# A change to a kernel

A Trainium2 kernel in raw Bass. Each change is traced through the code before it is run; then its result is given, and at the end why.

## The inputs

From the reference program:

~~~python
kernel_name = 'mk_gnn_ffn_d1_gnn_r8_cb85c2'
~~~

The reference program's inputs, by name, type and shape:

~~~text
x: float32 [384, 1024]
src: int32 [6144]
dst: int32 [6144]
edge_type_5: int32 [6144]
L0_gnn_edge_type_weights: float32 [4]
L0_gnn_wq: float32 [1024, 1024]
L0_gnn_bq: float32 [1024]
L0_gnn_wk: float32 [1024, 1024]
L0_gnn_bk: float32 [1024]
L0_gnn_wv: float32 [1024, 1024]
L0_gnn_bv: float32 [1024]
L0_gnn_wiq: float32 [1024, 1024]
L0_gnn_biq: float32 [1024]
L0_gnn_wik: float32 [1024, 1024]
L0_gnn_bik: float32 [1024]
L0_gnn_wiv: float32 [1024, 1024]
L0_gnn_biv: float32 [1024]
L0_gnn_wo: float32 [1024, 1024]
L0_gnn_bo: float32 [1024]
L0_ffn_q_w: float32 [1024, 1024]
L0_ffn_k_w: float32 [1024, 1024]
L0_ffn_v_w: float32 [64, 1024, 128]
L0_ffn_o_w: float32 [64, 128, 1024]
L0_ffn_sel_v_w: float32 [64, 1024]
L0_ffn_sel_o_w: float32 [64, 1024]
L0_ffn_route_scale: float32 [1]
~~~

## The kernel

This version passes the check below. Parts that the changes do not touch are left out, as marked.

~~~python
import concourse.bass as bass
from concourse import mybir
from contextlib import ExitStack
P = 128
N = 384
NT = N // P
D = 1024
KT = D // P
HALF = D // 2
EDGES = 6144
CHUNKS = EDGES // P
GD = 64
PAIRS = D // P
# ... lines 14 to 20 left out
RING = 3
BLOCKS = NT * NT - 1
U_VAL = 3 * PAIRS
U_WO = U_VAL + 3 * PAIRS
BEFORE_TURNS = 5
U_HEAD = U_WO + 8
SLOTS = 8
SLOT_TILES = SLOTS * P
LANE = 32
DIRECT = SLOTS
COPIES = 15
COPY_BUFS = 10
EXPERTS = 24
def value_block(i):
    return U_VAL + i + (2 if i == 7 else 0)
def pair_unit(pair, which):
    return U_VAL + (8 if pair else 7) + 2 * pair + which
VALUE_UNITS = [value_block(i) for i in range(8)]
def ring_order():
    yield "v", 0, 0
    yield "router",
    yield "v", 0, 1
    for h in range(FH):
        yield "q", h
        yield "k", h
        for i in range(0 if h else 2, 8):
            yield "v", h, i
    for i in range(8):
        yield "d", i
def laid_out():
    yield "q", 0
    yield "k", 0
    for h in range(FH):
        for i in range(8):
            yield "v", h, i
        if h:
            for i in range(8):
                yield "o", h - 1, i % 4 * 2 + i // 4
        if h < FH - 1:
            yield "q", h + 1
            yield "k", h + 1
    for i in range(8):
        yield "d", i
PLACE = {name: U_HEAD + 1 + n for n, name in enumerate(laid_out())}
UNITS = U_HEAD + 1 + len(PLACE)
R = {name: U_HEAD + n for n, name in enumerate(ring_order())}
PLACE["router",] = U_HEAD
U_ROUTER = R["router",]
assert U_HEAD % RING == 2 and U_ROUTER == U_HEAD + 1
# ... lines 70 to 75 stand in the diff
RB = 6
LB = 5
VF = ((2, 3, 4), (0, 1, 2))
SF = TF = (5, 6, 7)
YF = ((3, 4), (5, 6))
OF_LAST = ((7, 5, 6), (0, 3, 4))
STAGES = SLOTS
SOLO = 3
PIECE = CHUNKS // PAIRS
REPEATED = 2.0 ** 20
def q_bank(h):
    return 3 if h == 1 else 1
def k_bank(h):
    return 1 if h == 1 else 7
def context_bank(h):
    return 2 if h else 0
def turned_bank(h):
    return 0 if h else 1
def act_rows(n):
    return n // SLOTS * (SLOTS + SOLO) + n % SLOTS + min(n % SLOTS, SOLO)
def dve_rows(n):
    return n // SLOTS * (SLOTS - SOLO) + max(n % SLOTS - SOLO, 0)
def landed(h):
    return 16 * h
def dve_copies(h, r):
    return 8 * h + r + 1
def act_copies(h, r):
    return 7 * h + min(r + 1, 7)
class Tally:
    def __init__(self, sem):
        self.sem, self.n, self.turns = sem, 0, 0
    def add(self, instruction):
        instruction.then_inc(self.sem, 1)
        self.n += 1
    def value(self):
        return self.turns + self.n
    def enter(self, turn, per_turn):
        self.start, self.per_turn = self.n, per_turn
        self.turns = turn * per_turn
    def leave(self, turns):
        assert self.n - self.start == self.per_turn, (self.n - self.start, self.per_turn)
        self.n, self.turns = self.start + self.per_turn * turns, 0
def gnn_switch_kernel(nc, x_in, units, biases, bo, edge_type_weights, route_scale, edge_cols, src_row, dst_row, out):
    fp32, f32r, bf16 = mybir.dt.float32, mybir.dt.float32r, mybir.dt.bfloat16
    fp16, int32 = mybir.dt.float16, mybir.dt.int32
    ALU, ACT, AX = mybir.AluOpType, mybir.ActivationFunctionType, mybir.AxisListType.X
    ctx = ExitStack()
    with ctx:
# ... lines 124 to 136 left out
        oT_hi, oT_lo = hT_hi, hT_lo
# ... lines 138 to 162 left out
        S = scratch[:, 0:6 * N].rearrange("p (t n) -> p t n", t=6)
        pT = scratch[:, 3072:5376].rearrange("p (a m n) -> p a m n", a=2, m=NT)
# ... lines 165 to 178 left out
        bias = sb("bias", [P, 6, KT], fp32)
# ... lines 180 to 217 left out
        bank = [psum(f"bank{i}", 512) for i in range(3)]
# ... lines 219 to 228 left out
        hi_ready, unit_used = sem("hi_ready"), sem("unit_used")
# ... lines 230 to 248 left out
        scores_done, max_ready, exp_done, norm_done = (sem("scores_done"), sem("max_ready"), sem("exp_done"),
                                                       sem("norm_done"))
        probs_T, pT_done = sem("probs_T"), sem("pT_done")
# ... lines 252 to 283 left out
        def by_halves(tile, banks_of):
            return tile.rearrange("p (b g n) -> p b g n", g=2, n=GD)[:, 0:BLOCKS, banks_of, :]
# ... lines 286 to 296 left out
        def _(sp):
# ... lines 298 to 323 left out
            with sp.Fori(2, U_VAL // RING) as turn:
                for s in range(RING):
                    sp.wait_ge(lo_ready[s], turn)
                    sp.dma_start(w_raw[:, s, :], units[turn * RING + s]).then_inc(raw_landed[s], 16)
            def load_values(i):
# ... lines 329 to 331 left out
                first = U_VAL + 12 * (i // 4) + 2
                blocks = units[first:first + 10:3].rearrange("o p (k n) -> p k o n", k=KT)
                for kk in range(2):
                    sp.dma_start(w_raw[:, s, kk * HALF:(kk + 1) * HALF].rearrange("p (o n) -> p o n", o=4),
                                 blocks[:, i % 4 * 2 + kk, :, :]).then_inc((raw_landed, raw_second)[kk][s], 16)
# ... lines 337 to 352 left out
            for pair in range(2, PAIRS):
                for which in range(2):
                    load_pair(pair, which)
            with sp.Fori(U_WO // RING, U_HEAD // RING) as turn:
                for s in range(RING):
                    sp.wait_ge(lo_ready[s], turn)
                    sp.dma_start(w_raw[:, s, :], units[turn * RING + s]).then_inc(raw_landed[s], 16)
# ... lines 360 to 405 left out
            def load_sums(n):
# ... lines 407 to 409 left out
                dst = x[:, n, :] if n < NT else y_rows[n - NT]
                sp.dma_start(dst, sums_dram[n * P:(n + 1) * P, :]).then_inc(sums_landed[n % NT], 16)
# ... lines 412 to 425 left out
        def _(pool):
# ... lines 427 to 431 left out
            def rstds_of(turn, first, end):
                for t in range(first, end):
                    n = turn * NT + t + 1
# ... lines 435 to 470 left out
            for j in range(PAIRS):
# ... lines 472 to 488 left out
            with pool.Fori(U_VAL // RING + 2, U_HEAD // RING) as turn:
                for s in range(RING):
                    make_lo(turn * RING + s, s)
            make_lo(U_WO + 6, 0)
# ... lines 493 to 559 left out
        def _(act):
# ... lines 561 to 564 left out
            for dst, src in ((etw[:], edge_type_weights.partition_broadcast(P)), (bias[:], biases),
                             (rs[:], route_scale.partition_broadcast(P))):
                act.dma_start(dst, src).then_inc(consts_landed, 16)
            def hi_at(base, step, per):
                first, turn = base
                u = first + step
                s = u % RING
                landed = 16 * (u // RING + 1)
                act.wait_ge(raw_landed[s], turn * (16 * per // RING) + landed)
                act.wait_ge(unit_used, turn * per + (u - (RING - 1)))
                act.activation(w_hi[:, s, :], w_raw[:, s, :], ACT.Copy).then_inc(hi_ready, 1)
            def hi_fixed(u, fresh=False):
# ... lines 577 to 580 left out
                if not fresh:
                    act.wait_ge(unit_used, u - (RING - 1))
                act.activation(w_hi[:, s, :], w_raw[:, s, :], ACT.Copy).then_inc(hi_ready, 1)
            def normalise(turn, t):
                act.wait_ge(shift_ready, turn * NT + t + 1)
                act.activation(normed[:, t, :], x[:, t, :], ACT.Identity, scale=rstd[:, t:t + 1],
                               bias=shift[:, t:t + 1]).then_inc(normed_ready, 1)
            def first_hT_hi(t, f):
                act.wait_ge(normed_T, 2 * t + f + 1)
                act.activation(whole_to(hT_hi, t, f), whole_from(t, f), ACT.Copy).then_inc(hT_hi_done, 1)
            def hT_his(t):
                for f in range(2):
                    n = 2 * t + f
                    act.wait_ge(normed_T, LN_STEPS + n + 1)
                    act.activation(hT_hi[:, :, t * P + f * GD:t * P + (f + 1) * GD], from_bank(LN_BANKS[n]),
                                   ACT.Copy).then_inc(hT_hi_done, 1)
            def load_rows(piece_words):
                act.dma_start(rows[:, 0, :], src_row[piece_words].partition_broadcast(P)).then_inc(rows_landed, 16)
                act.dma_start(rows[:, 1, :], dst_row[piece_words].partition_broadcast(P)).then_inc(rows_landed, 16)
            normalise(0, 0)
            first_hT_hi(0, 0)
            first_hT_hi(0, 1)
            hi_fixed(0, fresh=True)
            for t in range(1, NT):
                for f in range(2):
                    first_hT_hi(t, f)
            hi_fixed(1, fresh=True)
            act.wait_ge(consts_landed, 16 * 3)
            act.activation(etw_abs[:], etw[:], ACT.Abs).then_inc(etw_abs_ready, 1)
            act.wait_ge(etw_abs_ready, 1)
            act.activation(w8[:], etw_abs[:], ACT.Exp, scale=-1.0).then_inc(etw_exp, 1)
            act.wait_ge(etw_exp, 1)
            act.activation(etw_abs[:], w8[:], ACT.Ln, bias=1.0).then_inc(etw_log, 1)
            hi_fixed(2, fresh=True)
            def qkv_hi_of(j, i, dst):
                act.wait_ge(unit_used, j * 3 + i + 1)
                act.activation(dst[:, j, :], bank[i][:, 0:N], ACT.Identity,
                               bias=bias[:, i, bass.ds(j, 1)]).then_inc(qkv_hi_done, 1)
            with act.Fori(0, PAIRS - 1) as j:
                act.wait_ge(keys_made, j + 1)
                load_rows(j + 1)
                for i, dst in enumerate((qT_hi, kT_hi, vT_hi)):
                    qkv_hi_of(j, i, dst)
                    hi_at((0, j), i + 3, 3)
            act.wait_ge(keys_made, PAIRS)
            load_rows(PAIRS)
            for i, dst in enumerate((qT_hi, kT_hi, vT_hi)):
                qkv_hi_of(PAIRS - 1, i, dst)
                hi_fixed(U_VAL + i)
            def q2_hi_of(pair):
                act.wait_ge(unit_used, pair_unit(pair, 0) + 1)
                act.activation(q2_hi[:], bank[6][:, 0:N], ACT.Identity, bias=bias[:, 3, pair:pair + 1]).then_inc(q2_hi_done, 1)
# ... lines 633 to 643 stand in the diff
                                   ACT.Copy).then_inc(pT_done, 1)
            def exp_of(pair, head):
                act.wait_ge(max_ready, pair * 2 + head + 1)
                for t in range(NT):
                    c = NT * head + t
                    act.activation(S[:, c, :], S[:, c, :], ACT.Exp, bias=neg_mx[:, c:c + 1],
                                   accum_out=row_sum[:, c:c + 1]).then_inc(exp_done, 1)
            def oT_hi_of(pair, at=6):
                act.wait_ge(pair_out, pair + 1)
                act.activation(oT_hi[:, pair, :], bank[at][:, 0:N], ACT.Identity,
                               bias=bias[:, 5, pair:pair + 1]).then_inc(oT_hi_done, 1)
            hi_fixed(U_VAL + 3)
            hi_fixed(U_VAL + 4)
            act.wait_ge(bo_added, PAIRS)
            act.wait_ge(edges_landed, 16 * CHUNKS)
            act.dma_start(mask8[:], mask_dram.rearrange("(t p n) k -> p t (n k)", t=NT, p=P)).then_inc(mask_landed, 16)
            for u in range(U_VAL + 5, pair_unit(1, 0)):
                hi_fixed(u)
            q2_hi_of(0)
            hi_fixed(pair_unit(1, 0))
            k2_hi_of(0)
            hi_fixed(pair_unit(1, 1))
            exp_of(0, 0)
            exp_of(0, 1)
            for j in range(1, PAIRS):
                q2_hi_of(j)
                hi_fixed(pair_unit(j, 0) + 2)
                hi_fixed(pair_unit(j, 1) + 2)
                pT_of(j - 1, 0)
                pT_of(j - 1, 1)
                k2_hi_of(j)
                oT_hi_of(j - 1)
# ... lines 676 to 686 stand in the diff
            hT_his(0)
            hi_fixed(U_HEAD)
            normalise(1, 1)
            hi_fixed(R["v", 0, 1])
            hT_his(1)
            hi_fixed(U_ROUTER)
            normalise(1, 2)
            hT_his(2)
            hi_fixed(R["q", 0])
            act.wait_ge(unit_used, U_ROUTER + 1)
            act.activation(route[:, 0].rearrange("p g e -> p (g e)"), bank[RF][:, 0:N], ACT.Exp,
                           scale=-1.0).then_inc(router_exp, 1)
            hi_fixed(R["k", 0])
            def f_hi_of(dst, b, done, need):
                act.wait_ge(unit_used, need)
                act.activation(dst[:], bank[b][:, 0:N], ACT.Copy).then_inc(done, 1)
            def f_exp_of(head):
                if head > 1:
                    act.wait_ge(y_landed[0], landed(head - 1))
                for t in range(NT):
                    act.wait_ge(f_max, head * NT + t + 1)
                    act.activation(F[:, t, :], bank[SF[t]][:, 0:N], ACT.Exp, bias=neg_mx[:, t:t + 1],
                                   scale=FFN_SCALE, accum_out=row_sum[:, t:t + 1]).then_inc(f_exp, 1)
            def fv_hi_of(head):
                act.wait_ge(v_gated, head * 6 + 6)
                act.activation(v2_hi[:], v_sum, ACT.Copy).then_inc(fv_hi_done, 1)
            def f_pT_hi_of(head, banks=TF):
                for g in range(2):
                    act.wait_ge(f_probs_T, head * NT + g + 1)
                    act.activation(by_halves(pT_hi[:].rearrange("p m n -> p (m n)"), g), from_bank(banks[g]),
                                   ACT.Copy).then_inc(f_pT_hi, 1)
                act.wait_ge(f_probs_T, head * NT + NT)
                act.activation(pT_hi[:, NT - 1, N - P:N], bank[banks[2]][:, 0:P], ACT.Copy).then_inc(f_pT_hi, 1)
            def context_of(head):
                act.wait_ge(f_context, head + 1)
                act.activation(context, bank[context_bank(head)][:, 0:N], ACT.Copy).then_inc(context_ready, 1)
            def hi_ring(*name):
                r = R[name]
                s = r % RING
                act.wait_ge(raw_landed[s], 16 * (r // RING + 1))
                act.wait_ge(unit_used, r - (RING - 1))
                act.activation(w_hi[:, s, :], w_raw[:, s, :], ACT.Copy).then_inc(hi_ready, 1)
            copy_register = [act.alloc_register(f"act_copy{n}") for n in range(COPIES // 2)]
            copy_value = [None] * (COPIES // 2)
            def copy_experts(h):
                act.wait_ge(experts_known, 3)
                act.load(copy_register, over_at[0:1, h, 16:16 + COPIES // 2])
# ... lines 734 to 736 left out
            def copy_out(h, m):
# ... lines 738 to 743 left out
                act.activation(copied[:, m % COPY_BUFS, :], late[:, bass.ds(copy_value[m // 2], D)],
                               ACT.Copy).then_inc(copied_act, 1)
# ... lines 746 to 749 left out
            def gcT_of(h):
                act.wait_ge(slots_T, 2 * h + 1)
                act.activation(by_halves(gcT[:].rearrange("p a n -> p (a n)"), 0),
                               turned(0).rearrange("p (b n) -> p b n", n=GD), ACT.Copy).then_inc(gcT_act, 1)
            def y_out(h, i, f):
# ... lines 755 to 761 left out
                act.activation(stage(i)[:, f * HALF:(f + 1) * HALF], bank[YF[i % 2][f]][:],
                               ACT.Copy).then_inc(y_act, 1)
            def gc_hi_of(e):
                act.wait_ge(gated_T, e + 1)
                act.activation(hT_hi[:, e, :], bank[1 + e % 2][:, 0:N], ACT.Copy).then_inc(gc_hi_done, 1)
# ... lines 767 to 824 left out
        def _(dve):
# ... lines 826 to 872 left out
            def make_lo(turn, s):
                dve.wait_ge(hi_ready, turn * RING + (s + 1))
# ... lines 875 to 877 left out
            def qkv_lo_of(j, i, dst, hi):
                dve.wait_ge(qkv_hi_done, j * 3 + i + 1)
                dve.scalar_tensor_tensor(dst[:, j, :], bank[i][:, 0:N], bias[:, i, bass.ds(j, 1)],
# ... lines 881 to 885 left out
            def repeats(j, first, end):
                dve.wait_ge(keys_made, j + 1)
                for c in range(first, end):
# ... lines 889 to 925 left out
            with dve.Fori(1, PAIRS) as j:
# ... lines 927 to 937 left out
            step.leave(PAIRS - 1)
            make_lo(PAIRS, 2)
            def split_lo(dst, src, hi, b, done):
                if b is None:
                    dve.tensor_tensor(dst, src, hi.bitcast(fp32), ALU.subtract).then_inc(done, 1)
                else:
                    dve.scalar_tensor_tensor(dst, src, b, hi.bitcast(fp32), ALU.add, ALU.subtract).then_inc(done, 1)
# ... lines 945 to 955 left out
                                  ALU.mult).then_inc(max_ready, 1)
            def norm_of(pair, head):
                cs = slice(NT * head, NT * head + NT)
                dve.wait_ge(exp_done, pair * 6 + NT * head + NT)
                step.add(dve.reciprocal(inv_sum[:, cs], row_sum[:, cs]))
                settled()
                for c in range(NT * head, NT * head + NT):
                    dve.tensor_scalar(S[:, c, :], S[:, c, :], inv_sum[:, c:c + 1], None,
                                      ALU.mult).then_inc(norm_done, 1)
            def values_of(g, t):
                if t < NT - 1:
                    dve.wait_ge(value_tile, (NT - 1) * g + t + 1)
                else:
                    dve.wait_ge(unit_used, value_block(4 * g + 3) + 1)
                dve.tensor_copy(values[g][:, t, :], bank[VALUE_BANKS[g][t]][:, 0:HALF]).then_inc(values_done, 1)
            def last_pT_of(pair):
                dve.wait_ge(probs_T, pair * 6 + 6)
                dve.tensor_copy(by_halves(pT[:, 1].rearrange("p m n -> p (m n)"), 1),
                                from_bank(NT + 1)).then_inc(pT_done, 1)
            def q2_lo_of(pair, b):
                dve.wait_ge(q2_hi_done, pair + 1)
                split_lo(q2_lo[:], bank[6][:, 0:N], q2_hi[:], b, q2_lo_done)
            def k2_lo_of(pair, b):
                dve.wait_ge(k2_hi_done, pair + 1)
                split_lo(k2_lo[:], bank[7][:, 0:N], k2_hi[:], b, k2_lo_done)
            def oT_lo_of(pair, at, b, src=6):
                dve.wait_ge(oT_hi_done, pair + 1)
                split_lo(oT_lo[:, at, :], bank[src][:, 0:N], oT_hi[:, at, :], b, oT_lo_done)
            dve.wait_ge(rows_landed, 32 * (PAIRS + 1))
            for t in range(NT):
                values_of(0, t)
            q2_lo_of(0, bias[:, 3, 0:1])
            k2_lo_of(0, bias[:, 4, 0:1])
            for t in range(NT):
                values_of(1, t)
            max_of(0, 0)
            max_of(0, 1)
            norm_of(0, 0)
            norm_of(0, 1)
            with dve.Fori(1, PAIRS) as j:
                step.enter(j - 1, 14)
                q2_lo_of(j, bias[:, 3, bass.ds(j, 1)])
                last_pT_of(j - 1)
                k2_lo_of(j, bias[:, 4, bass.ds(j, 1)])
                oT_lo_of(j - 1, j - 1, bias[:, 5, bass.ds(j - 1, 1)])
                max_of(j, 0)
                max_of(j, 1)
# ... lines 1003 to 1009 stand in the diff
            dve.wait_ge(unit_used, U_WO + 4)
            for t in range(NT):
                add_gnn(0, t)
            dve.wait_ge(out_added, NT)
            for t in range(NT):
                layer_stats(t, 0)
            make_lo((U_WO + 7) // RING, 1)
            for t in range(NT):
                if t < NT - 1:
                    dve.wait_ge(tile_done, t + 1)
                else:
                    dve.wait_ge(unit_used, U_WO + 8)
                add_gnn(1, t)
                dve.wait_ge(out_added, NT + t + 1)
                layer_stats(t, 1)
                layer_moments(t)
                if t == 1:
                    hT_los(0)
                    make_lo(U_HEAD // RING, U_HEAD % RING)
            for t in range(1, NT):
                hT_los(t)
                if t == 1:
                    dve.wait_ge(hi_ready, U_ROUTER + 1)
                    dve.tensor_tensor(w_lo[:, 1, :], w_raw[:, 1, :], w_hi[:, 1, :].bitcast(fp32),
                                      ALU.subtract).then_inc(lo_ready[1], 1)
            G = NT * GROUPS
            pick1, rest, pick2 = (route[:, a] for a in (2, 3, 4))
            top1, top2, rank = (best[:, a, :] for a in range(3))
            def spread(a):
                return a.unsqueeze(2).to_broadcast([P, G, FE])
            def in_bank(b, first, wide):
                return bank[b][:, first:first + wide]
            def grouped(a):
                return a.rearrange("p (g e) -> p g e", e=FE)
            ranked, left = grouped(in_bank(RB, 0, N)), grouped(in_bank(LB, 0, N))
            second, total = in_bank(LB, N, G), in_bank(LB, N + G, G)
            scale1, scale2 = in_bank(RB, N, G), in_bank(RB, N + G, G)
            dve.wait_ge(router_back, 1)
            step.add(dve.tensor_scalar(in_bank(RB, 0, N), in_bank(RB, 0, N), 1.0, None, ALU.add))
            settled()
            step.add(dve.reciprocal(left, ranked))
            settled()
            for top, pick in ((top1, pick1), (top2, pick2)):
                step.add(dve.tensor_reduce(top, left, AX, ALU.max))
                settled()
                step.add(dve.tensor_tensor(ranked, left, spread(top), ALU.is_equal))
# ... lines 1056 to 1061 left out
                if pick is pick2:
                    step.add(dve.tensor_reduce(second, left, AX, ALU.max))
                settled()
                if pick is pick1:
# ... lines 1066 to 1194 left out
            def f_lo_of(dst, hi, b, hi_done, lo_done, head):
                dve.wait_ge(hi_done, head + 1)
                split_lo(dst[:], bank[b][:, 0:N], hi[:], None, lo_done)
            def gate_copy(head):
                step.add(dve.tensor_copy(v_gate[:], gates[:, :, bass.ds(head * FE, FE)]))
            def gate_values(head, g, need):
                dve.wait_ge(unit_used, need)
# ... lines 1202 to 1234 left out
            def f_pT_lo_of(head, banks=TF):
                hi, lo = (tile[:].rearrange("p m n -> p (m n)") for tile in (pT_hi, pT_lo))
                for g in range(2):
                    dve.wait_ge(f_pT_hi, head * NT + g + 1)
                    split_lo(by_halves(lo, g), from_bank(banks[g]), by_halves(hi, g), None, f_pT_lo)
                dve.wait_ge(f_pT_hi, head * NT + NT)
                split_lo(pT_lo[:, NT - 1, N - P:N], bank[banks[2]][:, 0:P], pT_hi[:, NT - 1, N - P:N], None, f_pT_lo)
# ... lines 1242 to 1308 left out
            def add_out_tile(f, t, banks):
                dve.tensor_tensor(x[:, t, f * HALF:(f + 1) * HALF], bank[banks[t]][:, 0:HALF],
                                  x[:, t, f * HALF:(f + 1) * HALF], ALU.add).then_inc(out_added, 1)
            def add_out(f, need, banks):
                dve.wait_ge(unit_used, need)
                for t in range(NT):
                    add_out_tile(f, t, banks)
# ... lines 1316 to 1377 left out
                    dve.wait_ge(gated_T, e - 1)
                c = (GROUPS - 1) * FE + e
                dve.tensor_tensor(gated[:, e % 2, :].rearrange("p (t d) -> p t d", t=NT),
                                  bank[turned_bank(FH - 1)][:, 0:N].rearrange("p (t d) -> p t d", t=NT),
                                  gates[:, :, c:c + 1].to_broadcast([P, NT, P]), ALU.mult).then_inc(gated_ready, 1)
            def gc_lo_of(e):
                dve.wait_ge(gc_hi_done, e + 1)
                split_lo(hT_lo[:, e, :], bank[1 + e % 2][:, 0:N], hT_hi[:, e, :], None, gc_lo_done)
            def add_sums(t):
                dve.wait_ge(sums_landed[t], 32)
                dve.tensor_tensor(x[:, t, :], x[:, t, :], y_rows[t], ALU.add).then_inc(sums_added, 1)
            gate_context(0)
            y_out(FH - 2, SLOTS - 3)
            gate_context(1)
            lo_of("d", 2)
            y_out(FH - 2, SLOTS - 2)
            gc_lo_of(0)
            y_out(FH - 2, SLOTS - 1)
            gate_context(2)
            for e in range(1, FE):
                gc_lo_of(e)
                if e + 2 < FE:
                    gate_context(e + 2)
            for t in range(NT):
                add_sums(t)
            dve.wait_ge(sums_added, NT)
            add_out(0, R["d", 3] + 1, OF_LAST[0])
            for t in range(NT):
                if t < NT - 1:
                    dve.wait_ge(tile_done, NT - 1 + t + 1)
                else:
                    dve.wait_ge(unit_used, R["d", 7] + 1)
                add_out_tile(1, t, OF_LAST[1])
        @block.tensor
        def _(pe):
            def three(dst, a_hi, a_lo, b_hi, b_lo, first, last):
                pe.matmul(dst, a_hi, b_hi, start=first, stop=False)
                pe.matmul(dst, a_hi, b_lo, start=False, stop=False)
                return pe.matmul(dst, a_lo, b_hi, start=False, stop=last)
            def unit_ready(turns, u):
                pe.wait_ge(lo_ready[u % RING], turns + (u // RING + 1))
                return u % RING
            def column_unit(turns, u, dst, b_hi, b_lo, blocks=range(KT)):
                s = unit_ready(turns, u) if blocks[0] == 0 else u % RING
                for k in blocks:
                    c = slice(k * P, (k + 1) * P)
                    last = three(dst[:, 0:N], w_hi[:, s, c], w_lo[:, s, c], b_hi[:, k, :], b_lo[:, k, :], k == 0,
# ... lines 1425 to 1433 stand in the diff
                    for t in range(NT):
                        tok = slice(t * P, (t + 1) * P)
                        k = 2 * i + kk
                        if third and t == 2 and k == 0:
# ... lines 1438 to 1445 stand in the diff
                    tok = slice(t * P, (t + 1) * P)
                    for kk in range(2):
                        c = slice(kk * HALF, (kk + 1) * HALF)
                        k = 6 + kk
                        last = three(bank[banks[t]][:, 0:HALF], a_hi[:, k, tok], a_lo[:, k, tok], w_hi[:, s, c],
                                     w_lo[:, s, c], False, k == KT - 1)
                    last.then_inc(unit_used if t == NT - 1 else tile_done, 1)
            def turn(dst, src):
                return pe.transpose(dst, src, ident[:])
            def turn_by_halves(banks, blocks, done):
                for i, block in enumerate(blocks):
                    for g in range(2):
                        rows = slice(g * GD, (g + 1) * GD)
                        last = pe.transpose(banks[g][:, i * GD:(i + 1) * GD], block[rows, :], ident[rows, rows])
                        if i == len(blocks) - 1:
                            last.then_inc(done, 1)
            def keep_warm(times):
                for _ in range(times):
                    pe.matmul(bank[1][:, 0:P], ident[:], ident[:], start=True, stop=True)
            def first_normed_turns(t):
                if t:
                    pe.wait_ge(last_normed, t)
                else:
                    pe.wait_ge(normed_ready, 1)
                for f in range(2):
                    for k in range(4):
                        last = turn(bank[FIRST_BANKS[2 * t + f]][:, k * P:(k + 1) * P],
                                    normed[:, t, (4 * f + k) * P:(4 * f + k + 1) * P])
                    last.then_inc(normed_T, 1)
            def normed_turns(t):
                pe.wait_ge(normed_ready, 1 + t + 1)
                turn_by_halves((bank[LN_BANKS[2 * t]], bank[LN_BANKS[2 * t + 1]]),
                               [normed[:, t, k * P:(k + 1) * P] for k in range(KT)], normed_T)
            pe.wait_ge(pool_consts, 2)
            keep_warm(14)
            first_normed_turns(0)
            keep_warm(6)
            first_normed_turns(1)
            first_normed_turns(2)
            keep_warm(1)
            pe.wait_ge(hi_ready, 1)
            for k in range(KT):
                if k % 4 == 0:
                    pe.wait_ge(hT_hi_done, LN_STEPS - 1 + k // 4)
                pe.matmul(bank[0][:, 0:N], w_hi[:, 0, k * P:(k + 1) * P], hT_hi[:, k, :], start=k == 0, stop=False)
            unit_ready(0, 0)
            for k in range(KT):
                pe.matmul(bank[0][:, 0:N], w_lo[:, 0, k * P:(k + 1) * P], hT_hi[:, k, :], start=False, stop=False)
            for k in range(KT):
                if k % 4 == 0:
                    pe.wait_ge(hT_lo_done, LN_STEPS - 1 + k // 4)
                last = pe.matmul(bank[0][:, 0:N], w_hi[:, 0, k * P:(k + 1) * P], hT_lo[:, k, :], start=False,
                                 stop=k == KT - 1)
            last.then_inc(unit_used, 1)
            for i in range(1, 3):
                column_unit(0, i, bank[i], hT_hi, hT_lo)
            with pe.Fori(1, PAIRS) as j:
                for i in range(3):
                    pe.wait_ge(qkv_lo_done, j * 3 + (i - 2))
                    column_unit(j, i, bank[i], hT_hi, hT_lo)
            def scores_of(pair, emptied=None):
                pe.wait_ge(q2_lo_done, pair + 1)
                pe.wait_ge(k2_lo_done, pair + 1)
                for t in range(NT):
                    if emptied:
                        pe.wait_ge(emptied, NT + t + 1)
                    tok = slice(t * P, (t + 1) * P)
                    for n, (a, b) in enumerate(((q2_hi, k2_hi), (q2_hi, k2_lo), (q2_lo, k2_hi))):
                        for head in range(2):
                            p = slice(GD * head, GD * head + GD)
                            last = pe.matmul(bank[NT * head + t][:, 0:N], a[p, tok], b[p, :], start=n == 0,
                                             stop=n == 2)
                            if n == 2:
# ... lines 1519 to 1529 stand in the diff
                pe.wait_ge(pT_done, pair * 6 + 6)
                if pair:
                    pe.wait_ge(oT_lo_done, pair)
                pe.wait_ge(q2_lo_done, min(pair + 2, PAIRS))
                for m in range(NT):
                    for head in range(2):
                        d = pair % 4 * P + GD * head
                        last = pe.matmul(bank[at][GD * head:GD * head + GD, 0:N], values[pair // 4][:, m, d:d + GD],
                                         pT[:, head, m, :], start=m == 0, stop=m == NT - 1)
                last.then_inc(pair_out, 1)
            def value_rows(i):
                u, banks = value_block(i), VALUE_BANKS[i // 4]
                s = unit_ready(0, u)
                for kk in range(2):
                    c = slice(kk * HALF, (kk + 1) * HALF)
                    k = i % 4 * 2 + kk
                    if i < 4:
                        pe.wait_ge(qkv_lo_done, 3 * k + 3)
                    for t in range(NT):
                        tok = slice(t * P, (t + 1) * P)
                        last = three(bank[banks[t]][:, 0:HALF], vT_hi[:, k, tok], vT_lo[:, k, tok], w_hi[:, s, c],
                                     w_lo[:, s, c], k == 0, k == KT - 1)
                        if k == KT - 1 and t < NT - 1:
                            last.then_inc(value_tile, 1)
                last.then_inc(unit_used, 1)
            for i in range(7):
                value_rows(i)
            pe.wait_ge(values_done, NT)
            column_unit(0, pair_unit(0, 0), bank[6], qT_hi, qT_lo)
            column_unit(0, pair_unit(0, 1), bank[7], kT_hi, kT_lo)
            value_rows(7)
            scores_of(0, values_done)
            for j in range(1, PAIRS):
                if j > 1:
# ... lines 1564 to 1573 stand in the diff
            def project_by_tiles():
                s = unit_ready(0, U_WO)
                for t in range(NT):
                    if t == NT - 1:
                        pe.wait_ge(max_ready, PAIRS * 2 - 1)
                    for kk in range(2):
                        tok = slice(t * P, (t + 1) * P)
                        c = slice(kk * HALF, (kk + 1) * HALF)
# ... lines 1582 to 1600 stand in the diff
                tok = slice(t * P, (t + 1) * P)
                if t == NT - 1:
                    normed_turns(0)
                for k in range(2, KT):
                    u = U_WO + 4 + k // 2
                    s = unit_ready(0, u) if t == 0 and k % 2 == 0 else u % RING
                    c = slice(k % 2 * HALF, (k % 2 + 1) * HALF)
                    last = three(bank[WO_BANKS[1][t]][:, 0:HALF], oT_hi[:, k, tok], oT_lo[:, k, tok], w_hi[:, s, c],
                                 w_lo[:, s, c], False, k == KT - 1)
                    if t == NT - 1 and k % 2:
                        last.then_inc(unit_used, 1)
                if t < NT - 1:
                    last.then_inc(tile_done, 1)
            def first_values_of(i, t):
                r = R["v", 0, i]
                s = unit_ready(0, r)
                pe.wait_ge(hT_lo_done, LN_STEPS + 2 * t + 2)
                tok = slice(t * P, (t + 1) * P)
                for kk in range(2):
                    c = slice(kk * HALF, (kk + 1) * HALF)
                    k = 2 * i + kk
                    last = three(bank[VF[0][t]][:, 0:HALF], hT_hi[:, k, tok], hT_lo[:, k, tok], w_hi[:, s, c],
                                 w_lo[:, s, c], k == 0, False)
                if t == NT - 1:
                    last.then_inc(unit_used, 1)
            normed_turns(1)
            pe.wait_ge(out_added, 2 * NT)
            first_values_of(0, 0)
            first_values_of(0, 1)
            normed_turns(2)
            first_values_of(1, 0)
            first_values_of(1, 1)
            first_values_of(0, 2)
            column_unit(0, U_ROUTER, bank[RF], hT_hi, hT_lo)
            first_values_of(1, 2)
            pe.wait_ge(router_exp, 1)
            for t in range(NT):
                last = turn(bank[RB][:, t * P:(t + 1) * P], scratch[:, t * P:(t + 1) * P])
            last.then_inc(router_back, 1)
            def value_unit(h, i):
                g = i // 4
                third = (v_gated, h * 6 + 1) if g else None
                row_unit(0, R["v", h, i], VF[g], hT_hi, hT_lo, i % 4, third)
            def f_scores_of(head):
                pe.wait_ge(fq_lo_done, head + 1)
                pe.wait_ge(fk_lo_done, head + 1)
                for t in range(NT):
# ... lines 1648 to 1650 left out
            def f_probs_of(head, banks=TF):
                pe.wait_ge(f_norm, head * NT + NT)
                blocks = [F[:, n % NT, n // NT * P:(n // NT + 1) * P] for n in range(BLOCKS + 1)]
                turn_by_halves((bank[banks[0]], bank[banks[1]]), blocks[:BLOCKS], f_probs_T)
                turn(bank[banks[2]][:, 0:P], blocks[BLOCKS]).then_inc(f_probs_T, 1)
# ... lines 1656 to 1662 left out
            def context_turns(h):
                pe.wait_ge(context_ready, h + 1)
                for t in range(NT):
                    last = turn(bank[turned_bank(h)][:, t * P:(t + 1) * P], context[:, t * P:(t + 1) * P])
# ... lines 1667 to 1680 left out
            def slot_turns(h):
                turn_by_halves((turned(0), turned(1)), [slots[:, n, :] for n in range(SLOTS)], slots_T)
# ... lines 1683 to 1724 left out
            def gated_turns(e):
# ... lines 1726 to 1728 left out
                for t in range(NT):
                    last = turn(bank[1 + e % 2][:, t * P:(t + 1) * P], gated[:, e % 2, t * P:(t + 1) * P])
# ... lines 1731 to 1787 left out
            def dense_unit(n):
                u = R["d", n]
                f, i = n // 4, n % 4
                s = unit_ready(0, u)
                for kk in range(2):
                    k = 2 * i + kk
                    c = slice(kk * HALF, (kk + 1) * HALF)
                    if f == 0:
                        pe.wait_ge(gc_lo_done, k + 1)
                    for t in range(NT):
                        if n == 0 and kk == 0 and t == 1:
# ... lines 1799 to 1803 left out
                    if kk:
                        last.then_inc(unit_used, 1)
# ... lines 1806 to 1810 left out
            s = unit_ready(0, R["d", 7])
            for t in range(NT):
                tok = slice(t * P, (t + 1) * P)
                for kk in range(2):
                    c = slice(kk * HALF, (kk + 1) * HALF)
                    last = three(bank[OF_LAST[1][t]][:, 0:HALF], hT_hi[:, 6 + kk, :][:, tok], hT_lo[:, 6 + kk, :][:, tok],
                                 w_hi[:, s, c], w_lo[:, s, c], False, kk == 1)
                last.then_inc(unit_used if t == NT - 1 else tile_done, 1)
def kernel(**inputs):
# ... lines 1820 to 1848 left out
    arrays = {
# ... lines 1850 to 1855 left out
        "edge_cols": np.stack([a[n].reshape(CHUNKS, P).T for n in ("src", "dst", "edge_type_5")], axis=1),
        "src_row": np.concatenate([a["src"], a["src"][:PIECE * P]]).reshape(PAIRS + 1, PIECE * P),
        "dst_row": np.concatenate([a["dst"], a["dst"][:PIECE * P]]).reshape(PAIRS + 1, PIECE * P),
# ... lines 1859 to 1868 left out
~~~

## The check

Each version is built for the chip and then run in the instruction-level simulator with its race detector on. The run must end, and the outputs must be finite and agree with the reference within bounds. A version can fail by a data race, a semaphore race, a deadlock, NaN or inf, wrong values, a read of memory that it has not written, or a refusal by the build. The simulator fills memory that was never written with NaN and refuses most reads of bytes that still belong to an earlier tile.

## Change 1, to the kernel above

~~~diff
--- before.py
+++ after.py
@@ -70,6 +70,7 @@
 FIRST_BANKS = (6, 7, 3, 4, 5, 2)
 LN_BANKS = (6, 7, 3, 4, 5, 0)
 WO_BANKS = ((7, 6, 0), (3, 4, 5))
+CLOSING_BANKS = (3, 1)
 VALUE_BANKS = ((5, 6, 7), (0, 1, 2))
 LN_STEPS = 2 * NT
 RF = 1
@@ -633,11 +634,11 @@
             def k2_hi_of(pair):
                 act.wait_ge(unit_used, pair_unit(pair, 1) + 1)
                 act.activation(k2_hi[:], bank[7][:, 0:N], ACT.Identity, bias=bias[:, 4, pair:pair + 1]).then_inc(k2_hi_done, 1)
-            def pT_of(pair, head, group=None):
-                banks = NT * (head if group is None else group)
-                alone = group is not None
+            def pT_of(pair, head, alone=False):
+                banks = CLOSING_BANKS[head] if alone else NT * head
                 act.wait_ge(probs_T, pair * 6 + (NT * head + 1 if alone else head + 1))
-                act.activation(pT[:, head, NT - 1, N - P:N], bank[banks + 2][:, 0:P], ACT.Copy).then_inc(pT_done, 1)
+                last = bank[5][:, head * P:(head + 1) * P] if alone else bank[banks + 2][:, 0:P]
+                act.activation(pT[:, head, NT - 1, N - P:N], last, ACT.Copy).then_inc(pT_done, 1)
                 for g in range(2 if alone or head == 0 else 1):
                     act.wait_ge(probs_T, pair * 6 + (NT * head + 2 if alone else 2 * head + 3) + g)
                     act.activation(by_halves(pT[:, head].rearrange("p m n -> p (m n)"), g), from_bank(banks + g),
@@ -676,11 +677,11 @@
                 exp_of(j, 0)
                 exp_of(j, 1)
             hi_fixed(U_WO + 2)
-            pT_of(PAIRS - 1, 0, 1)
             hi_fixed(U_WO + 3)
-            pT_of(PAIRS - 1, 1, 1)
+            pT_of(PAIRS - 1, 0, True)
+            pT_of(PAIRS - 1, 1, True)
             hi_fixed(U_WO + 4)
-            oT_hi_of(PAIRS - 1, 1)
+            oT_hi_of(PAIRS - 1, 3)
             for u in range(U_WO + 5, U_HEAD):
                 hi_fixed(u)
             normalise(1, 0)
@@ -1003,7 +1004,7 @@
                 norm_of(j, 0)
                 norm_of(j, 1)
             step.leave(PAIRS - 1)
-            oT_lo_of(PAIRS - 1, PAIRS - 1, bias[:, 5, PAIRS - 1:PAIRS], 1)
+            oT_lo_of(PAIRS - 1, PAIRS - 1, bias[:, 5, PAIRS - 1:PAIRS], 3)
             def add_gnn(f, t):
                 dve.tensor_tensor(x[:, t, f * HALF:(f + 1) * HALF], bank[WO_BANKS[f][t]][:, 0:HALF],
                                   x[:, t, f * HALF:(f + 1) * HALF], ALU.add).then_inc(out_added, 1)
@@ -1425,9 +1426,9 @@
                                  k == KT - 1)
                 if blocks[-1] == KT - 1:
                     last.then_inc(unit_used, 1)
-            def row_unit(turns, u, banks, a_hi, a_lo, i, third=None, second_half=None, halves=(0, 1)):
-                s = unit_ready(turns, u) if 0 in halves else u % RING
-                for kk in halves:
+            def row_unit(turns, u, banks, a_hi, a_lo, i, third=None, second_half=None):
+                s = unit_ready(turns, u)
+                for kk in range(2):
                     c = slice(kk * HALF, (kk + 1) * HALF)
                     if kk and second_half:
                         pe.wait_ge(*second_half)
@@ -1438,8 +1439,7 @@
                             pe.wait_ge(*third)
                         last = three(bank[banks[t]][:, 0:HALF], a_hi[:, k, tok], a_lo[:, k, tok], w_hi[:, s, c],
                                      w_lo[:, s, c], k == 0, k == KT - 1)
-                if 1 in halves:
-                    last.then_inc(unit_used, 1)
+                last.then_inc(unit_used, 1)
             def closing_row_unit(u, banks, a_hi, a_lo):
                 s = unit_ready(0, u)
                 for t in range(NT):
@@ -1519,11 +1519,11 @@
                                 last.then_inc(scores_done, 1)
             def probs_block(head, n):
                 return S[:, NT * head + n % NT, n // NT * P:(n // NT + 1) * P]
-            def last_probs_of(pair, head, group):
+            def last_probs_of(pair, head, dst):
                 pe.wait_ge(norm_done, pair * 6 + NT * head + NT)
-                turn(bank[NT * group + 2][:, 0:P], probs_block(head, BLOCKS)).then_inc(probs_T, 1)
-            def first_probs_of(head, group):
-                turn_by_halves((bank[NT * group], bank[NT * group + 1]), [probs_block(head, n) for n in range(BLOCKS)],
+                turn(dst, probs_block(head, BLOCKS)).then_inc(probs_T, 1)
+            def first_probs_of(head, first):
+                turn_by_halves((bank[first], bank[first + 1]), [probs_block(head, n) for n in range(BLOCKS)],
                                probs_T)
             def attend(pair, at=6):
                 pe.wait_ge(values_done, NT * (pair // 4 + 1))
@@ -1564,10 +1564,10 @@
                     pe.wait_ge(oT_lo_done, j - 1)
                 column_unit(0, pair_unit(j, 0), bank[6], qT_hi, qT_lo)
                 column_unit(0, pair_unit(j, 1), bank[7], kT_hi, kT_lo, range(BEFORE_TURNS))
-                last_probs_of(j - 1, 0, 0)
-                last_probs_of(j - 1, 1, 1)
+                last_probs_of(j - 1, 0, bank[2][:, 0:P])
+                last_probs_of(j - 1, 1, bank[5][:, 0:P])
                 first_probs_of(0, 0)
-                first_probs_of(1, 1)
+                first_probs_of(1, NT)
                 column_unit(0, pair_unit(j, 1), bank[7], kT_hi, kT_lo, range(BEFORE_TURNS, KT))
                 attend(j - 1)
                 scores_of(j)
@@ -1582,19 +1582,16 @@
                         last = three(bank[WO_BANKS[0][t]][:, 0:HALF], oT_hi[:, kk, tok], oT_lo[:, kk, tok],
                                      w_hi[:, s, c], w_lo[:, s, c], kk == 0, False)
                 last.then_inc(unit_used, 1)
-            def project(n, second_half=None, halves=(0, 1)):
-                row_unit(0, U_WO + n, WO_BANKS[n // 4], oT_hi, oT_lo, n % 4, second_half=second_half, halves=halves)
+            def project(n, second_half=None):
+                row_unit(0, U_WO + n, WO_BANKS[n // 4], oT_hi, oT_lo, n % 4, second_half=second_half)
             pe.wait_ge(oT_lo_done, PAIRS - 1)
             project_by_tiles()
-            project(1, halves=(0,))
-            last_probs_of(PAIRS - 1, 0, 1)
-            first_probs_of(0, 1)
-            project(1, halves=(1,))
-            pe.wait_ge(pT_done, PAIRS * 6 - NT)
-            last_probs_of(PAIRS - 1, 1, 1)
-            first_probs_of(1, 1)
+            project(1)
+            for head in range(2):
+                last_probs_of(PAIRS - 1, head, bank[5][:, head * P:(head + 1) * P])
+                first_probs_of(head, CLOSING_BANKS[head])
             project(2)
-            attend(PAIRS - 1, 1)
+            attend(PAIRS - 1, 3)
             project(3, (oT_lo_done, PAIRS))
             project(4)
             for t in range(NT):
~~~

### Trace

1. The hunks, in order.
- Constants: adds `CLOSING_BANKS = (3, 1)`.
- ACT `pT_of`: `alone` becomes a flag. The block pair is read from banks 3,4 (head 0) or 1,2 (head 1), and the remnant from `bank[5][:, head*P:(head+1)*P]`. Semaphores `probs_T`, `pT_done`.
- ACT tail: `hi_fixed(U_WO + 3)` moves ahead of both `pT_of`; `oT_hi_of` reads bank 3 instead of bank 1.
- DVE: the last `oT_lo_of` reads bank 3 instead of bank 1.
- PE `row_unit`: `halves` is removed (two hunks); `unit_ready` and the `unit_used` increment become unconditional.
- PE `last_probs_of`/`first_probs_of`: take a destination or a first bank instead of a group.
- PE pair loop: the same calls rewritten with banks 2, 5, 0 and 3.
- PE closing: `project(1)` whole, then both heads' transposes; `pe.wait_ge(pT_done, PAIRS * 6 - NT)` is gone; `attend` writes bank 3.

2. Pair loop, j=1. `last_probs_of(0, 0, bank[2][:, 0:P])` and `last_probs_of(0, 1, bank[5][:, 0:P])` are the old groups 0 and 1 (3*0+2=2, 3*1+2=5). `first_probs_of(0, 0)` gives banks 0,1; `first_probs_of(1, NT)` gives 3,4. With `alone` false, `banks = NT * head` and the remnant is `bank[banks + 2][:, 0:P]`. The ordinary trips, j=1 through 7, are unchanged.

3. Closing counts, pair 7. PE increments `probs_T` from 42: remnant head 0 gives 43, the halves of head 0 give 44 and 45, remnant head 1 gives 46, its halves 47 and 48. ACT head 0 waits 43, then 44 and 45; head 1 waits 42+4=46, then 47 and 48. Each call with `alone` copies one remnant and two halves, so `pT_done` goes 42 to 45 to 48. `attend(7, 3)` waits `pair * 6 + 6` = 48. The counts agree.

4. Does the moved `hi_fixed(U_WO + 3)` deadlock? It waits `unit_used >= u - (RING-1)` = U_WO+1, met when `project_by_tiles` ends. That needs only unit U_WO, converted before this point: `pair_unit(7, 0) + 2` = U_VAL+24 = U_WO, and `pair_unit(7, 1) + 2` = U_WO+1 serves `project(1)`. ACT then reaches `pT_of`, fed by PE after `project(1)`. `hi_fixed(U_WO + 4)` waits U_WO+2, reached at the end of `project(1)`. No cycle appears.

5. Does `row_unit` still keep its ring? `unit_ready` is taken once and `last.then_inc(unit_used, 1)` fires once per unit, so the total for unit U_WO+1 is the same as with two half calls. No remaining call passes `halves`.

6. Banks 1 and 2 for head 1: their last contents are scores of head 0, `bank[NT * head + t]`, read by DVE `max_of(7, 0)`. PE waits `norm_done` 48 before the head 1 transposes. `norm_of(7, 1)` waits `exp_done` 48, whose exponentials wait `max_ready` 16. The reads are therefore behind. Banks 3,4,5 for head 0 keep the wait `norm_done` 45 they had; the `norm_of` instructions also follow `max_of(7, 1)` on DVE, with `settled()` between. The body of `settled()` is left out, but this hazard is not altered by the diff.

7. Bank 3 after head 0. `attend(7, 3)` overwrites it after `pT_done` 48, so ACT's copy of bank 3 has completed. `oT_hi_of(7, 3)` waits `pair_out` 8, and DVE waits `oT_hi_done` 8. `project(2)` and `project(3)` use banks 7,6,0. The first write of `WO_BANKS[1]` = (3,4,5) is in `project(4)`, after `project(3)` waited `(oT_lo_done, PAIRS)`. Bank 3 is thus read out in time; banks 4 and 5 were released by `pT_done` 48. Bank 2 is next written by `first_values_of`, later still on PE. These uses close.

8. Bank 5 between the two heads. PE writes columns 0:128 for head 0 and raises `probs_T` to 43. ACT then does
`act.activation(pT[:, head, NT - 1, N - P:N], last, ACT.Copy)` with `last = bank[5][:, 0:128]`. PE meanwhile issues 16 transposes into banks 3 and 4, waits `norm_done` 48, and writes `bank[5][:, 128:256]`. Can that write coincide with ACT's read?
The bytes are disjoint (0:512 against 512:1024 of the bank), so no value is overwritten; a transpose that clears written bits leaves the data of the other columns. But both accesses lie in the same bank on all 128 partitions.

9. What orders them? The read is released at `probs_T` 43. The write waits only for `norm_done` 48, incremented by DVE `norm_of(7, 1)`, which waits `exp_done` 48. ACT issues those exponentials before the remnant copy, so that chain says nothing about the copy being complete. `pT_done` 43 would carry it, but the next PE wait on `pT_done` is inside `attend`, at 48. The removed `pe.wait_ge(pT_done, PAIRS * 6 - NT)` = 45 was exactly the order between head 0's copies and the head 1 write of bank 5. It went because the block pairs no longer share banks; the remnants still share one.

10. Is disjointness of columns enough? The Trainium skill's PSUM page states that a TensorE write and a ScalarE read on one bank × quadrant at the same time raise a collision even at disjoint columns, return wrong data to the reader, and that guards go by bank × quadrant, not by address. Elsewhere in the printed code each 128-column remnant had its own bank (2 or 5), and ACT and DVE reads of one bank are chained by `qkv_hi_done`, `q2_hi_done` and `oT_hi_done`.

11. Would timing hide it? With ACT prompt, the copy of 128 columns likely finishes during the 16 transposes. ACT can be late, though: it runs `exp_of(7, 1)`, `hi_fixed(U_WO + 2)` and `hi_fixed(U_WO + 3)` first, the last two also waiting on `raw_landed`. Nothing in the semaphores excludes an overlap, so a detector that works by order at bank level sees an unordered pair; one that compares bytes, or only actual overlap, might not.

12. Weighing. Counts, ring units, banks 1 to 4 and the closing accumulations hold, and the values are right if nothing collides. The one fault is bank 5: PE's remnant of head 1 against ACT's remnant read of head 0, ordered by no printed wait after the `pT_done` wait was removed. The forecast is a race by PSUM bank conflict, with some chance of a pass because the columns do not overlap.

Verdict before the run: it fails with a data race (chance of passing: 39 in 100).

### Result

The version failed with a data race.

~~~text
PsumBankConflict: PSUM bank conflict (core 0): Activation READ(bank5) and the earlier PE WRITE(bank5) both use PSUM bank 5, partitions 0-31, and nothing orders them: the earlier instruction is PE instruction #1627 and engine Activation is only synchronized with PE instructions through #1610.
Prior Instruction I-6169 :  PE Matmult wait:S[norm_done]>=48 out=[dt.float32@bank5_set+128:[[512, 128], [1, 128]]] in=[dt.float32@ident_set:[[128, 128], [1, 128]], dt.float32@scratch_set+2176:[[6144, 128], [1, 128]]] start_tensor_calc=True stop_tensor_calc=True is_transpose=True tile_size=(128, 128) tile_position=(0, 0)  update:S[probs_T]++1
Current Instruction I-1755 : ACT Activation wait:S[probs_T]>=43 out=[dt.float32@scratch_set+4096:[[6144, 128], [1, 128]]] in=[dt.float32@bank5_set:[[512, 128], [1, 128]], 0, 1, 0] func=ActivationFunctionType.Copy  update:S[pT_done]++1
~~~

## Trying a fix

Steps 8 and 9 found this: PE #1627 writes `bank5_set+128` after `norm_done` 48 only, while ACT's copy released by `probs_T` 43 may still read bank 5. PE must first see that copy's `pT_done`, 43; no whole bank is free for a second remnant.

~~~diff
--- before.py
+++ after.py
@@ -1589,4 +1589,6 @@
             project(1)
             for head in range(2):
+                if head:
+                    pe.wait_ge(pT_done, PAIRS * 6 - 5)
                 last_probs_of(PAIRS - 1, head, bank[5][:, head * P:(head + 1) * P])
                 first_probs_of(head, CLOSING_BANKS[head])
~~~

The count 43 is 42 from seven pairs plus head 0's remnant copy, so the second write of bank 5 follows that read. ACT's later increments follow the counted one, so the semaphore is safe. No cycle shows: the copy needs only `probs_T` 43 and `hi_fixed` units whose `unit_used` counts precede the wait. The remaining risk is another bank conflict that this one hid, in banks 1 to 4; the traced waits cover those. Chance of passing: 91 in 100.

The patched version passed the check.

The pass confirms the one wait at 43; no chip ran it. It cures the fault by waiting for a single copy, and gives up the overlap of head 1's transposes with it. "must first see" is too strong: ACT could instead wait until PE had written both remnants. "needs only `probs_T` 43 and `hi_fixed` units" omits `exp_of`, which waits for `max_ready`. Cover of banks 1 to 4 likely rests on left-out `max_of` lines.

## Why change 1 failed

The rule that decides is order by bank and quadrant, not by column; the checker applies it, and the Trainium skill's PSUM page gives it for the chip. The earlier kernel also put both remnants in one bank, and `pe.wait_ge(pT_done, PAIRS * 6 - NT)` kept them apart. A chip would be harmed if the write and the read overlapped. Not run on a chip.

The trace in hindsight. Step 9 decided it, and its remark that `pT_done` 43 would carry the order is borne out by the patched version. One side remark is false. Step 10: "each 128-column remnant had its own bank (2 or 5)" elsewhere; `f_probs_of` puts its remnant in `bank[banks[2]]`, which with `TF = (5, 6, 7)` is bank 7. The verdict does not depend on it. The result settles step 11's doubt: the checker objects to an unordered pair in one bank though the columns are disjoint. Step 6 leans on the left-out `settled()` and on `max_of`, whose opening lines are left out, and says so only of the former. Step 4's "needs only unit U_WO" counts units alone: `project_by_tiles` also waits for `max_ready` 15, and `oT_lo_done` 7 is waited for before it. No cycle follows, since ACT issues `oT_hi_of(6)` and waits for `max_ready` in `exp_of` before it reaches `hi_fixed(U_WO + 3)`.

To carry over. When a change moves some PSUM accesses to separate banks and drops the wait that guarded the shared ones, check whether any remaining access still shares a bank and quadrant with another engine's: disjoint columns do not stand in for an order between two engines there.
